# A change to a kernel

A Trainium2 kernel in raw Bass for eight cores. Each change is traced through the code before it is run; then its result is given, and at the end why.

## The inputs

The reference program's inputs, by name, type and shape, before any split over the cores:

~~~text
L0_attn_hidden_states: float32 [2, 4096, 2048]
L0_attn_Wq: float32 [2048, 2048]
L0_attn_Wk: float32 [2048, 512]
L0_attn_Wv: float32 [2048, 512]
L0_attn_Wo: float32 [2048, 2048]
L0_ffn_gate_w: int32 [8192, 2048]
L0_ffn_gate_scale: float32 [8192]
L0_ffn_up_w: int32 [8192, 2048]
L0_ffn_up_scale: float32 [8192]
L0_ffn_down_w: int32 [2048, 8192]
L0_ffn_down_scale: float32 [2048]
~~~

## The kernel

This version passes the check below. Parts that the changes do not touch are left out, as marked.

~~~python
import contextlib
import numpy as np
import ml_dtypes
import concourse.bass as bass
import concourse.mybir as mybir
from concourse.bass_utils import run_bass_kernel_spmd
F32 = mybir.dt.float32
BF16 = mybir.dt.bfloat16
F16 = mybir.dt.float16
I32 = mybir.dt.int32
U16 = mybir.dt.uint16
AF = mybir.ActivationFunctionType
ALU = mybir.AluOpType
AX = mybir.AxisListType
B, S, D = 2, 4096, 2048
HQ, HKV, HD = 16, 4, 128
NCORES = 8
T = 1024
HALO = 512
TK = T + HALO
KC = D // 128
IC = 8192 // 128
NQT = T // 128
EPS = 1e-5
BIG = 1.0e30
HALF = 32
NP = IC // 2
HP = NP // 2
FIN = 12
NIT = HQ * NQT
NPR = 8
LAG = 13
PLAG = 11
NQU = 28
SB0 = 16512
KB = 1024
def build_nc():
    nc = bass.Bass("TRN2", target_bir_lowering=False)
    x_own = nc.dram_tensor("x_own", [KC, 128, T], F32, kind="ExternalInput")
    x_halo = nc.dram_tensor("x_halo", [128, KC * HALO], F32, kind="ExternalInput")
    x_res = nc.dram_tensor("x_res", [NQT, 128, D], F32, kind="ExternalInput")
    masks = nc.dram_tensor("masks", [128, 512], BF16, kind="ExternalInput")
    later = nc.dram_tensor("later", [128, 128], U16, kind="ExternalInput")
    parts = nc.dram_tensor("parts", [128, 1024], BF16, kind="ExternalInput")
    wq_os = nc.dram_tensor("wq_os", [HQ, 128, 2048], F32, kind="ExternalInput")
    wk_os = nc.dram_tensor("wk_os", [HKV, 128, 2048], F32, kind="ExternalInput")
    wv_ks = nc.dram_tensor("wv_ks", [KC, 128, 512], F32, kind="ExternalInput")
    wo_bs = nc.dram_tensor("wo_bs", [4, 128, HQ * 512], F32, kind="ExternalInput")
    wg_is = nc.dram_tensor("wg_is", [IC, 128, 2048], I32, kind="ExternalInput")
    wu_is = nc.dram_tensor("wu_is", [IC, 128, 2048], I32, kind="ExternalInput")
    wd_bs = nc.dram_tensor("wd_bs", [4, 16, 128, 2048], I32, kind="ExternalInput")
    gu_scl = nc.dram_tensor("gu_scl", [128, 128], F32, kind="ExternalInput")
    d_scl = nc.dram_tensor("d_scl", [128, D], F32, kind="ExternalInput")
    ident = nc.dram_tensor("ident", [128, 128], BF16, kind="ExternalInput")
    y1s = nc.dram_tensor("y1s", [NQT, 128, D], F32)
    y_out = nc.dram_tensor("y", [NQT, 128, D], F32, kind="ExternalOutput")
    def at(name, cols, dt, off):
        return nc.alloc_sbuf_tensor_at(name, [128, cols], dt, offset=SB0 + off)
    xo = at("xo", KC * T, BF16, 0)
    xh = at("xh", KC * HALO, BF16, 32 * KB)
    wv = at("wv", KC * 512, BF16, 48 * KB)
    wk = at("wk", HKV * 2048, BF16, 64 * KB)
    vT = at("vT", 12 * 512, BF16, 80 * KB)
# ... lines 64 to 79 left out
    Sx = [at(f"Sx{i}", D, F32, s_off[i] * KB) for i in range(NQT)]
    yA, yC = at("yA", KC * 512, F16, 80 * KB), at("yC", KC * 512, F16, 96 * KB)
    yT3, yT2, yT4 = [at(n, 8 * 512, F16, o * KB) for n, o in (("yT3", 32), ("yT2", 48), ("yT4", 40))]
    y1b = [at(f"y1b{i}", D, F16, (112, 116, 40, 44)[i % 4] * KB) for i in range(8)]
    raw_off = [136, 140, 144, 148, 160, 164, 112, 116]
    raw = [at(f"raw{i}", 2048, F16, raw_off[i] * KB) for i in range(8)]
# ... lines 86 to 114 left out
    def hcols(c, a, n):
        return ht[c // 4][:, T * (c % 4) + a:T * (c % 4) + a + n]
    with contextlib.ExitStack() as ctx:
        ps = [ctx.enter_context(nc.psum_tensor(f"ps{i}", [128, 1024], F32)) for i in range(4)]
        def bank(b):
            return ps[b // 2][:, 512 * (b % 2):512 * (b % 2) + 512]
        def sem(name):
            return ctx.enter_context(nc.semaphore(name))
        ld_xv = [sem(f"ld_xv{k}") for k in range(KC)]
        ld_wk = [[sem(f"ld_wk{g}_{q}") for g in range(3)] for q in range(2)]
        ld_halo = [sem(f"ld_halo{c}") for c in range(2)]
# ... lines 126 to 129 left out
        ld_xr = [[sem(f"ld_xr{b}_{i}") for i in range(2)] for b in range(1, 4)]
        ld_tr = [sem(f"ld_tr{i}") for i in range(NQT)]
        ld_gu = [sem(f"ld_gu{i}") for i in range(8)]
        ld_wd = [sem(f"ld_wd{i}") for i in range(4)]
# ... lines 134 to 144 left out
        ld_pt = [sem(f"ld_pt{i}") for i in range(8)]
        ve_wo, ve_bn, ve_ag, ve_eps, ve_rs, ve_nm, ve_y7 = (sem("ve_wo"), sem("ve_bn"), sem("ve_ag"), sem("ve_eps"),
                                                            sem("ve_rs"), sem("ve_nm"), sem("ve_y7"))
        ve_t3, ve_t2, ve_t4, ve_t1, ve_cw, ve_s = (sem("ve_t3"), sem("ve_t2"), sem("ve_t4"), sem("ve_t1"),
                                                   sem("ve_cw"), sem("ve_s"))
        ve_b, ve_u2, ve_u3, ve_c21, ve_u4, ve_c22, ve_c12 = (sem("ve_b"), sem("ve_u2"), sem("ve_u3"), sem("ve_c21"),
                                                             sem("ve_u4"), sem("ve_c22"), sem("ve_c12"))
        ve_h, ve_cd, ve_dx, ve_da, ve_cf = sem("ve_h"), sem("ve_cd"), sem("ve_dx"), sem("ve_da"), sem("ve_cf")
        ac_p, ac_exp, ac_q, ac_sd, ac_y1, ac_cw, ac_a, ac_sil, ac_yn = (
            sem("ac_p"), sem("ac_exp"), sem("ac_q"), sem("ac_sd"), sem("ac_y1"), sem("ac_cw"), sem("ac_a"),
            sem("ac_sil"), sem("ac_yn"))
        ve_fx, ve_fa, ve_fb, ve_fg, ve_fr, ve_fn, ve_y2 = (
# ... lines 157 to 159 left out
        def qunit(u):
            if u < 4:
                return u, 1
            return 4 + (u - 4) // 8 * 4 + u % 4, (u - 4) // 4 % 2
        Q2, Q3, Q1, Q4 = 0, 2, 4, 6
        def rslot(p, m, r):
            return 4 * (p % 2) + 2 * r + m
        def cslot(p, q, m):
            return (8 * p + q + m) % 12
        def cfree(e, p, k):
            c = 8 * p + k
            if c >= 12:
                q, kk = (c - 12) // 8, (c - 12) % 8
                e.wait_ge(pe_m, 14 * q + (4, 5, 6, 7, 10, 11, 12, 13)[kk] + 1)
            elif k in (2, 3) or c >= 6:
                e.wait_ge(pe_wo, 32)
        def wpos(b, j):
            if (b, j) == (0, 7):
                return 9
            if b == 1 and j < 2:
                return 7 + j
            return 8 * b + j
# ... lines 182 to 184 left out
        WA = 32
        NW = len(slabs)
        @block.tensor
        def _(t):
            def free(b, r):
                if r == 2 or r == 3:
                    t.wait_ge(ve_p, 8 * (r - 1) + b + 1)
                elif b % 2 == 0:
                    t.wait_ge(ve_p, (0, 4, 0, 0, 24)[r] + b // 2 + 1)
                else:
                    t.wait_ge(ac_p, (0, 4, 0, 0, 8)[r] + b // 2 + 1)
# ... lines 196 to 214 left out
            for c in range(4):
                t.wait_ge(ld_halo[c // 2], 32)
                for j in range(8):
                    if c == 0:
                        free(j, 3)
                    for k in range(4 * c, 4 * c + 4):
                        xk = xh[:, HALO * k:HALO * k + HALO]
                        if j < 4:
                            mm = t.matmul(bank(j), xk[:, 128 * j:128 * j + 128], wv[:, 512 * k:512 * k + 512],
                                          start=(k == 0), stop=(k == KC - 1))
                        else:
                            mm = t.matmul(bank(j), wk[:, 2048 * (j - 4) + 128 * k:2048 * (j - 4) + 128 * k + 128], xk,
                                          start=(k == 0), stop=(k == KC - 1))
                    if c == 3:
                        mm.then_inc(pe_p, 1)
            for hh in range(4):
                t.wait_ge(ld_wq[hh], 16)
                free(hh, 4)
                for k in range(KC):
                    mm = t.matmul(bank(hh), wq[hh][:, 128 * k:128 * k + 128], xo[:, T * k:T * k + 512],
                                  start=(k == 0), stop=(k == KC - 1))
                mm.then_inc(pe_p, 1)
            def values(m):
                g, qt = m // 8, m % 8
                t.wait_ge(ve_part, 2 * m + 2)
                if m >= 2:
                    t.wait_ge(ac_pv, m - 1)
                for b in range(5):
                    vo = 512 * (qt + b) + 128 * g
                    mm = t.matmul(bank(6 + m % 2), vT[:, vo:vo + 128],
                                  pT[m % 3][:, 512 * b:512 * b + 512], start=(b == 0), stop=(b == 4))
                mm.then_inc(pe_pv, 1)
# ... lines 247 to 262 left out
            for n in range(NIT + 16):
# ... lines 264 to 293 left out
                if n < 4 * NQU:
# ... lines 295 to 300 left out
                    for k in range(4 * (n % 4), 4 * (n % 4) + 4):
                        mm = t.matmul(bank(4 + u % 2), wq[h % 12][:, 128 * k:128 * k + 128],
                                      xo[:, T * k + 512 * tt:T * k + 512 * tt + 512],
                                      start=(k == 0), stop=(k == KC - 1))
                    if n % 4 == 3:
                        mm.then_inc(pe_q, 1)
# ... lines 307 to 324 left out
            def empty(p, x):
                if p % HP == 0 and x < 8:
                    if p == 0:
                        t.wait_ge(ve_wo, 24 + x + 1)
                    else:
                        t.wait_ge(ve_dx, 24 + x + 1)
                    return
                q, y = (14 * p + x - 8) // 14, (14 * p + x - 8) % 14
                reader = (ac_a, ve_b, ve_u2, ve_u3, ve_c21, ve_c22, ve_c12)[y // 2]
                t.wait_ge(reader, 2 * q + y % 2 + 1)
            def product(p, x, w, y):
                for k in range(8):
                    mm = t.matmul(bank((14 * p + x) % 8), w[:, 128 * k:128 * k + 128],
                                  y[:, 512 * k:512 * k + 512], start=(k == 0), stop=(k == 7))
                mm.then_inc(pe_m, 1)
            def pair(p):
                for m in range(2):
                    t.wait_ge(ac_cw, 2 * p + m + 1)
                    empty(p, m)
                    if p == 0 and m == 0:
                        for j in range(4):
                            t.wait_ge(ld_tr[j], 16)
                    product(p, m, raw[rslot(p, m, 0)][:, 0:1024], yA[:, 0:4096])
                for m in range(2):
# ... lines 349 to 368 left out
                for m in range(2):
                    t.wait_ge(ve_s, 8 * p + m + 1)
                    empty(p, 10 + m)
                    if p == 0 and m == 0:
                        t.wait_ge(ve_t1, 1)
                    product(p, 10 + m, cmb[cslot(p, Q1, m)], yC[:, 0:4096])
                for m in range(2):
                    t.wait_ge(ve_s, 8 * p + 6 + m + 1)
                    empty(p, 12 + m)
                    if p == 0 and m == 0:
                        for j in range(4, NQT):
                            t.wait_ge(ld_tr[j], 16 if j < NQT - 1 else 32)
                    product(p, 12 + m, cmb[cslot(p, Q4, m)], yC[:, 4096:8192])
            def down(lo, hi, q):
                for d in range(lo, hi):
# ... lines 384 to 441 left out
        def slab_read(e, w):
            d, _, _ = slabs[w]
            if w == first_slab[d] + len(stages[d][2]) - 1:
                e.wait_ge(pe_dt, 8 * d + 8)
            else:
                e.wait_ge(pe_wd, w + 1 - d)
        @block.vector
        def _(v):
            def cen2(p, m):
                r = rslot(p, m, 1)
                v.wait_ge(ld_gu[r], 16 * (p // 2 + 1))
                v.tensor_scalar(raw[r][:, :], raw[r][:, :], -128.0, None, ALU.add).then_inc(ve_cw, 1)
            def quarter(p, m, i, k):
                return raw[rslot(p, m, i - 1)][:, 1024 * (k - 1):1024 * k]
            def sum1(p, m):
                v.wait_ge(ve_cw, 2 * p + m + 1)
                cfree(v, p, Q1 + m)
                if p > 0:
                    v.wait_ge(ve_s, 8 * p)
                v.tensor_tensor(cmb[cslot(p, Q1, m)][:, :], quarter(p, m, 2, 1), quarter(p, m, 2, 2),
                                ALU.add).then_inc(ve_s, 1)
            def sum2(p, m):
                v.wait_ge(ac_cw, 2 * p + m + 1)
                v.wait_ge(ve_s, 8 * p + m + 1)
                cfree(v, p, Q2 + m)
                v.tensor_tensor(cmb[cslot(p, Q2, m)][:, :], cmb[cslot(p, Q1, m)][:, :], quarter(p, m, 1, 1),
                                ALU.subtract).then_inc(ve_s, 1)
            def sum3(p, m):
                cfree(v, p, Q3 + m)
                v.tensor_tensor(cmb[cslot(p, Q3, m)][:, :], quarter(p, m, 1, 1), quarter(p, m, 2, 1),
                                ALU.subtract).then_inc(ve_s, 1)
            def sum4(p, m):
                v.wait_ge(ve_s, 8 * p + 2 + m + 1)
                cfree(v, p, Q4 + m)
                v.tensor_tensor(cmb[cslot(p, Q4, m)][:, :], quarter(p, m, 1, 2), cmb[cslot(p, Q2, m)][:, :],
                                ALU.subtract).then_inc(ve_s, 1)
            def cen_wd(w):
                v.wait_ge(ld_wd[w % 4], 16 * (w // 4 + 1))
                v.tensor_scalar(wd[w % 4][:, :], wd[w % 4][:, :], -128.0, None, ALU.add).then_inc(ve_cd, 1)
            def cen_wf(n):
                v.wait_ge(ld_wf[n // 6], 96)
                v.tensor_scalar(wdf[n][:, :], wdf[n][:, :], -128.0, None, ALU.add).then_inc(ve_cf, 1)
# ... lines 484 to 515 left out
            def add_wo(b, j):
                if b == 0:
                    v.wait_ge(ld_xr0[j], 16)
                else:
                    v.wait_ge(ld_xr[b - 1][j // 4], 64)
                v.wait_ge(pe_wo, wpos(b, j) + 1)
                sl = Sx[j][:, 512 * b:512 * b + 512]
                v.tensor_tensor(sl, sl, bank(j if b > 0 else 4 + j % 2), ALU.add).then_inc(ve_wo, 1)
            def far_keys(m):
                for r in range(4):
                    v.wait_ge(ld_pt[4 * (m % 2) + r], 16 * (m // 2 + 1))
                if m >= 3:
                    v.wait_ge(pe_pv, m - 2)
                v.tensor_tensor(pT[m % 3][:, 0:512], pT[m % 3][:, 2048:2560], prt[:, 512:1024],
                                ALU.mult).then_inc(ve_part, 1)
            def own_keys(m):
                v.wait_ge(ve_part, 2 * m + 1)
                v.tensor_tensor(pT[m % 3][:, 2048:2560], pT[m % 3][:, 2048:2560], prt[:, 0:512],
                                ALU.mult).then_inc(ve_part, 1)
# ... lines 535 to 582 left out
                v.reciprocal(rs1[n][:, :], sd[n][:, :]).then_inc(ve_rs, 1)
                v.wait_ge(ve_rs, n + 1)
                v.scalar_tensor_tensor(nm1[n][:, :], mv[n][:, 0:1], -1.0, rs1[n][:, :], ALU.mult,
                                       ALU.mult).then_inc(ve_nm, 1)
            v.wait_ge(ve_nm, NQT)
            v.wait_ge(ld_tr[NQT - 5], 16)
            v.tensor_scalar(y1b[NQT - 1][:, 1024:2048], Sx[NQT - 1][:, 1024:2048], rs1[NQT - 1][:, :], nm1[NQT - 1][:, :],
                            ALU.mult, ALU.add).then_inc(ve_y7, 1)
            def tok(buf, j):
                return buf.rearrange("p (k q) -> p k q", k=8)[:, :, 128 * j:128 * j + 128]
            yB11, yB21 = yA[:, 0:4096], yA[:, 4096:8192]
            yB12, yB22 = yC[:, 0:4096], yC[:, 4096:8192]
            def t3_t2(j):
                v.wait_ge(ld_tr[4 + j], 16 if j < 3 else 32)
                v.tensor_tensor(tok(yT3[:, :], j), tok(yB22, j), tok(yB12, j), ALU.subtract).then_inc(ve_t3, 1)
                v.wait_ge(ve_t3, j + 1)
                if j == 0:
                    for i in range(4):
                        v.wait_ge(ld_tr[i], 16)
                v.tensor_tensor(tok(yT2[:, :], j), tok(yT3[:, :], j), tok(yB11, j), ALU.add).then_inc(ve_t2, 1)
            def c11(p, m):
                v.wait_ge(pe_m, 14 * p + 2 + m + 1)
                v.wait_ge(ac_a, 2 * p + m + 1)
                if p > 0:
                    if m == 0:
                        v.wait_ge(ac_sil, 4 * p - 3)
                    else:
                        v.wait_ge(ve_h, 4 * p - 3)
                if p == HP:
                    v.wait_ge(st_yb[0], 256)
                v.tensor_tensor(rb[m][:, :], ra[m][:, :], bank((14 * p + 2 + m) % 8), ALU.add).then_inc(ve_b, 1)
            def u2(p, m):
                v.wait_ge(pe_m, 14 * p + 4 + m + 1)
                v.wait_ge(ve_b, 2 * p + m + 1)
                v.tensor_tensor(ra[m][:, :], ra[m][:, :], bank((14 * p + 4 + m) % 8), ALU.add).then_inc(ve_u2, 1)
            def u3(p, m):
                v.wait_ge(pe_m, 14 * p + 6 + m + 1)
                v.wait_ge(ve_u2, 2 * p + m + 1)
                if p > 0:
                    if m == 0:
                        v.wait_ge(ac_sil, 4 * p - 1)
                    else:
                        v.wait_ge(ve_h, 4 * p - 1)
                if p == HP:
                    v.wait_ge(st_yb[1], 256)
                v.tensor_tensor(rc[m][:, :], ra[m][:, :], bank((14 * p + 6 + m) % 8), ALU.add).then_inc(ve_u3, 1)
            def c21(p, m):
                v.wait_ge(pe_m, 14 * p + 8 + m + 1)
                v.wait_ge(ve_u3, 2 * p + m + 1)
                if p > 0:
                    if m == 0:
                        v.wait_ge(ac_sil, 4 * p - 2)
                    else:
                        v.wait_ge(ve_h, 4 * p - 2)
                v.tensor_tensor(rd[m][:, :], rc[m][:, :], bank((14 * p + 8 + m) % 8),
                                ALU.subtract).then_inc(ve_c21, 1)
            def u4_c22(p, m):
                v.wait_ge(pe_m, 14 * p + 10 + m + 1)
                v.wait_ge(ve_u3, 2 * p + m + 1)
                v.tensor_tensor(ra[m][:, :], ra[m][:, :], bank((14 * p + 10 + m) % 8), ALU.add).then_inc(ve_u4, 1)
                v.wait_ge(ve_c21, 2 * p + m + 1)
                v.tensor_tensor(rc[m][:, :], rc[m][:, :], bank((14 * p + 10 + m) % 8), ALU.add).then_inc(ve_c22, 1)
            def c12(p, m):
                v.wait_ge(pe_m, 14 * p + 12 + m + 1)
                v.wait_ge(ve_u4, 2 * p + m + 1)
                v.tensor_tensor(ra[m][:, :], ra[m][:, :], bank((14 * p + 12 + m) % 8), ALU.add).then_inc(ve_c12, 1)
            def hprod(p, x):
                i, tt = ((2 * p, 0), (2 * p + 1, 0), (2 * p + 1, 1), (2 * p, 1))[x]
                v.wait_ge(ac_sil, 4 * p + x + 1)
                if x == 0:
                    v.wait_ge(ve_b, 2 * p + 2)
                elif x == 1:
                    v.wait_ge(ve_c21, 2 * p + 2)
                elif x == 2:
                    v.wait_ge(ve_c22, 2 * p + 2)
                else:
                    v.wait_ge(ve_c12, 2 * p + 2)
                src = (rb, rd, rc, ra)[x][1][:, :]
                if x == 0 and p in (0, 2, 4):
                    v.wait_ge(st_sp[p // 4], (64, 80, 96)[p // 2])
                v.scalar_tensor_tensor(hcols(i % HALF, 512 * tt, 512), src, gus[:, 64 + i:65 + i],
                                       sil[x % 2][:, :], ALU.mult, ALU.mult).then_inc(ve_h, 1)
            def hpair(p, slab):
                more = p + 1 < NP
                c11(p, 0)
                c11(p, 1)
                hprod(p, 0)
                if more:
                    cen2(p + 1, 0)
                    cen2(p + 1, 1)
                u2(p, 0)
                if more:
                    sum1(p + 1, 0)
                u2(p, 1)
                if more:
                    sum1(p + 1, 1)
                u3(p, 0)
                if more:
                    sum2(p + 1, 0)
                u3(p, 1)
                if more:
                    sum2(p + 1, 1)
                c21(p, 0)
                if more:
                    sum3(p + 1, 0)
                c21(p, 1)
                if more:
                    sum3(p + 1, 1)
                hprod(p, 1)
                if more:
                    sum4(p + 1, 0)
                u4_c22(p, 0)
                if more:
                    sum4(p + 1, 1)
                u4_c22(p, 1)
                hprod(p, 2)
                if slab is not None:
                    cen_wd(slab)
                    cen_wd(slab + 1)
                c12(p, 0)
                c12(p, 1)
                hprod(p, 3)
            def first_pair():
                t3_t2(0)
                t3_t2(1)
                sum3(0, 0)
                sum3(0, 1)
                t3_t2(2)
                t3_t2(3)
                v.wait_ge(pe_wo, 32)
                v.wait_ge(ve_t2, 4)
                v.tensor_tensor(yT4[:, :], yT2[:, :], yB21, ALU.subtract).then_inc(ve_t4, 1)
                c11(0, 0)
                c11(0, 1)
                v.wait_ge(ve_t3, 4)
                v.tensor_tensor(yB12, yB12, yB11, ALU.subtract).then_inc(ve_t1, 1)
                sum4(0, 0)
                sum4(0, 1)
                v.wait_ge(ld_scl, 16)
                hprod(0, 0)
                for m in range(2):
                    u2(0, m)
                for m in range(2):
                    u3(0, m)
                for m in range(2):
                    c21(0, m)
                hprod(0, 1)
                for m in range(2):
                    u4_c22(0, m)
                hprod(0, 2)
                for m in range(2):
                    c12(0, m)
                hprod(0, 3)
                for m in range(2):
                    cen2(1, m)
                for m in range(2):
                    sum1(1, m)
                for m in range(2):
                    sum2(1, m)
                for m in range(2):
                    sum3(1, m)
                for m in range(2):
                    sum4(1, m)
            def evac(d, j, b):
                v.wait_ge(pe_dt, 8 * d + j + 1)
                if 8 * d + j >= 2:
                    v.wait_ge(ve_da, 8 * d + j - 1)
                v.tensor_tensor(tmp[j % 2][:, :], bank(j), dsc[:, 512 * b:512 * b + 512],
                                ALU.mult).then_inc(ve_dx, 1)
            def accum(d, j, b):
                v.wait_ge(ve_dx, 8 * d + j + 1)
                if d < 4:
                    v.wait_ge(ac_yn, 8 * d + j + 1)
                    sl = ybk[j][:, :]
                else:
                    v.wait_ge(ld_sy[b], 128)
                    sl = Sy[j][:, 512 * b:512 * b + 512]
                v.tensor_tensor(sl, sl, tmp[j % 2][:, :], ALU.add).then_inc(ve_da, 1)
            def down(lo, hi):
                end = first_slab[hi - 1] + len(stages[hi - 1][2])
                nxt = first_slab[lo] + 2
                for d in range(lo, hi):
                    _, b, ss = stages[d]
                    last = first_slab[d] + len(ss) - 1
                    while nxt <= min(last + 1, end - 1):
                        cen_wd(nxt)
                        nxt += 1
                    if d == lo:
                        v.wait_ge(ve_h, 4 * HP if lo == 0 else 4 * NP)
                        v.wait_ge(ld_dsc, 16)
                    evac(d, 0, b)
                    for j in range(1, 8):
                        evac(d, j, b)
                        accum(d, j - 1, b)
                        if j == 4 and nxt < end:
                            cen_wd(nxt)
                            nxt += 1
                    accum(d, 7, b)
                    if d in (4, 6):
                        for n in range(3 * d - 12, 3 * d - 6):
                            cen_wf(n)
            first_pair()
            for p in range(1, HP):
                hpair(p, 0 if p == HP - 1 else None)
            down(0, 4)
            for p in range(HP, NP):
                hpair(p, WA if p == NP - 1 else None)
            down(4, 8)
            NF = 4 * NQT
            def stats(n):
                j, b = n // 4, n % 4
                v.wait_ge(po_fa, n + 1)
                dst = bsl if j == NQT - 1 else bst[j]
                v.bn_stats(dst[:, 6 * b:6 * b + 6], Sy[j][:, 512 * b:512 * b + 512]).then_inc(ve_fb, 1)
            def norm(j):
                v.wait_ge(ve_fb, 4 * j + 4 if j < NQT - 1 else 4 * j + 5)
                v.bn_aggr(mv[j][:, :], bst[j][:, :] if j < NQT - 1 else bsl[:, :]).then_inc(ve_fg, 1)
                v.wait_ge(ac_fs, j + 1)
                v.reciprocal(rs[j][:, :], sd[j][:, :]).then_inc(ve_fr, 1)
                v.wait_ge(ve_fr, j + 1)
                v.scalar_tensor_tensor(nm[j][:, :], mv[j][:, 0:1], -1.0, rs[j][:, :], ALU.mult,
                                       ALU.mult).then_inc(ve_fn, 1)
            for n in range(NF - 1):
                j, b = n // 4, n % 4
                v.wait_ge(pe_f, n + 1)
                if n == 0:
                    v.wait_ge(ve_da, 64)
                if n >= 4:
                    v.wait_ge(po_fa, n - 3)
                v.tensor_tensor(tmf[n % 4][:, :], bank(4 * (j % 2) + b), dsc[:, 512 * b:512 * b + 512],
                                ALU.mult).then_inc(ve_fx, 1)
                if n >= 1:
                    stats(n - 1)
                    if b == 0:
                        norm(j - 1)
            last = Sy[NQT - 1]
            v.wait_ge(po_fa, NF - 4)
            for q in range(2):
                a = 1536 + 256 * q
                tq = tmf[3][:, 256 * q:256 * q + 256]
                v.wait_ge(pe_f, NF + q)
                v.tensor_tensor(tq, bank(7 - 7 * q)[:, 0:256], dsc[:, a:a + 256],
                                ALU.mult).then_inc(ve_fx, 1)
                v.wait_ge(ve_fx, NF + q)
                v.tensor_tensor(last[:, a:a + 256], last[:, a:a + 256], tq, ALU.add).then_inc(ve_fa, 1)
                v.wait_ge(ve_fa, q + 1)
                v.bn_stats(bsl[:, 18 + 6 * q:24 + 6 * q], last[:, a:a + 256]).then_inc(ve_fb, 1)
                if q == 0:
                    stats(NF - 2)
            norm(NQT - 1)
            v.wait_ge(ve_fn, NQT)
            for a in (0, 512, 1024):
                yl = last[:, a:a + 512]
                v.tensor_scalar(yl, yl, rs[NQT - 1][:, :], nm[NQT - 1][:, :], ALU.mult, ALU.add).then_inc(ve_y2, 1)
        @block.scalar
        def _(s):
            for j in range(1, 8, 2):
                s.wait_ge(pe_p, j + 1)
                s.copy(pv[j][:, :], bank(j)).then_inc(ac_p, 1)
            for j in range(1, 8, 2):
                s.wait_ge(pe_p, 8 + j + 1)
                s.copy(pk[j][:, :], bank(j)).then_inc(ac_p, 1)
            for j in (1, 3):
                s.wait_ge(pe_p, 32 + j + 1)
                s.copy(vT[:, 512 * j:512 * j + 512], bank(j)).then_inc(ac_p, 1)
            for g in (1, 3):
                s.wait_ge(pe_p, 36 + g + 1)
                s.copy(kT[:, TK * g:TK * g + HALO], bank(4 + g)).then_inc(ac_p, 1)
            for hh in (1, 3):
                s.wait_ge(pe_p, 40 + hh + 1)
                s.activation(qT[0][:, T * hh:T * hh + 512], bank(hh), AF.Copy, bias=0.0,
                             scale=-1.0 / HD).then_inc(ac_p, 1)
            def attn_out(m):
                g, qt = m // 8, m % 8
                s.wait_ge(pe_pv, m + 1)
                out = attn[:, T * 4 * g:T * 4 * g + 4 * T].rearrange("p (h q) -> p h q", h=4)
                s.copy(out[:, :, 128 * qt:128 * qt + 128],
                       bank(6 + m % 2).rearrange("p (h q) -> p h q", h=4)).then_inc(ac_pv, 1)
            for n in range(NIT + 14):
                if n > LAG and n % 4 == (LAG + 1) % 4 and n - LAG - 1 < NIT - 4:
                    attn_out((n - LAG - 1) // 4)
                if n >= NIT:
                    continue
                if n >= 4 and n % 4 == 0 and n <= 4 * NQU:
                    u = n // 4 - 1
                    h, tt = qunit(u)
                    s.wait_ge(pe_q, u + 1)
                    s.activation(qT[(h // 4) % 2][:, T * (h % 4) + 512 * tt:T * (h % 4) + 512 * tt + 512],
                                 bank(4 + u % 2), AF.Copy, bias=0.0, scale=-1.0 / HD).then_inc(ac_q, 1)
                s.wait_ge(ve_min, n + 1)
                if n >= NPR:
                    s.wait_ge(ld_pt[n % 8], 16 * (n // 8))
                s.activation(prb[n % NPR][:, :], bank(n % 3), AF.Exp, bias=mins[n % 8][:, :],
                             scale=-1.0, accum_out=sums[n % 8][:, :]).then_inc(ac_exp, 1)
            attn_out(NIT // 4 - 1)
            def spill(j):
                s.dma_start(y1s[j, :, :], Sx[j][:, :]).then_inc(st_sp[min(j // 2, 1)], 16)
            def cen1(p, m):
                r = rslot(p, m, 0)
                s.wait_ge(ld_gu[r], 16 * (p // 2 + 1))
                s.activation(raw[r][:, :], raw[r][:, :], AF.Copy, bias=-128.0, scale=1.0).then_inc(ac_cw, 1)
            def spill_block(j, b):
                s.dma_start(y1s[j, :, 512 * b:512 * b + 512], Sx[j][:, 512 * b:512 * b + 512]).then_inc(st_sp[0], 16)
            for b in range(3):
                s.wait_ge(ve_wo, wpos(b, 0) + 1)
                spill_block(0, b)
            cen1(0, 0)
            cen1(0, 1)
            s.wait_ge(ve_eps, 1)
            for n in range(NQT):
                s.wait_ge(ve_ag, n + 1)
                s.activation(sd[n][:, :], mv[n][:, 1:2], AF.Sqrt, bias=eps[:, :]).then_inc(ac_sd, 1)
                if n == 0:
                    spill_block(0, 3)
                s.wait_ge(ve_nm, n + 1)
                if n >= 4:
                    s.wait_ge(ld_tr[n - 4], 16)
                e = D if n < NQT - 1 else 1024
                s.activation(y1b[n][:, 0:e], Sx[n][:, 0:e], AF.Identity, bias=nm1[n][:, :],
                             scale=rs1[n][:, :]).then_inc(ac_y1, 1)
            s.wait_ge(ld_scl, 16)
            def copy_a(p, m):
                s.wait_ge(pe_m, 14 * p + m + 1)
                if p > 0:
                    if m == 0:
                        s.wait_ge(ac_sil, 4 * p)
                    else:
                        s.wait_ge(ve_h, 4 * p)
                if p == HP:
                    s.wait_ge(st_yb[0], 256)
                s.copy(ra[m][:, :], bank((14 * p + m) % 8)).then_inc(ac_a, 1)
            def sil_of(p, x):
                i = 2 * p + (0, 1, 1, 0)[x]
                s.wait_ge((ve_b, ve_c21, ve_c22, ve_c12)[x], 2 * p + 1)
                src = (rb, rd, rc, ra)[x][0][:, :]
                if 4 * p + x >= 2:
                    s.wait_ge(ve_h, 4 * p + x - 1)
                if p == HP and x == 0:
                    s.wait_ge(ve_da, 32)
                s.activation(sil[x % 2][:, :], src, AF.Silu, bias=0.0, scale=gus[:, i:i + 1]).then_inc(ac_sil, 1)
            def spair(p):
                copy_a(p, 0)
                copy_a(p, 1)
                if 0 < p < NP - 1:
                    cen1(p + 1, 0)
                sil_of(p, 0)
                if 0 < p < NP - 1:
                    cen1(p + 1, 1)
                if p == 0:
                    s.wait_ge(st_sp[0], 64)
                    spill(1)
                if 1 <= p <= 3:
                    spill(2 * p)
                    spill(2 * p + 1)
                sil_of(p, 1)
                if p == 0:
                    cen1(1, 0)
                    cen1(1, 1)
                sil_of(p, 2)
                sil_of(p, 3)
            for p in range(HP):
                spair(p)
            for d in range(4):
                s.wait_ge(ld_yb, 128 * (d + 1))
                for j in range(NQT):
                    s.activation(ybk[j][:, :], ybk[j][:, :], AF.Identity, bias=nm1[j][:, :],
                                 scale=rs1[j][:, :]).then_inc(ac_yn, 1)
            for p in range(HP, NP):
                spair(p)
            for j in range(NQT):
                s.wait_ge(ve_fg, j + 1)
                s.activation(sd[j][:, :], mv[j][:, 1:2], AF.Sqrt, bias=eps[:, :]).then_inc(ac_fs, 1)
                s.wait_ge(ve_fn, j + 1)
                for a, e in ((0, 1024), (1024, 2048)) if j < NQT - 1 else ((1536, 2048),):
                    yl = Sy[j][:, a:e]
                    s.activation(yl, yl, AF.Identity, bias=nm[j][:, :], scale=rs[j][:, :]).then_inc(ac_y2, 1)
                    if j == NQT - 1:
                        s.wait_ge(ac_y2, 2 * j + 1)
                        s.dma_start(y_out[j, :, a:e], yl).then_inc(st_y, 16)
        @block.gpsimd
        def _(g):
            for q in range(2):
                for k in range(8 * q, 8 * q + 8):
                    g.dma_start(wv[:, 512 * k:512 * k + 512], wv_ks[k, :, :]).then_inc(ld_xv[k], 16)
                    g.dma_start(xo[:, T * k:T * k + T], x_own[k, :, :]).then_inc(ld_xv[k], 16)
                for i in range(HKV):
                    a = 1024 * q
                    g.dma_start(wk[:, 2048 * i + a:2048 * i + a + 1024],
                                wk_os[i, :, a:a + 1024]).then_inc(ld_wk[q][min(i, 2)], 16)
            for i in range(4):
                g.dma_start(xh[:, 4 * HALO * i:4 * HALO * i + 4 * HALO],
                            x_halo[:, 4 * HALO * i:4 * HALO * i + 4 * HALO]).then_inc(ld_halo[i // 2], 16)
            for h in range(8):
                g.dma_start(wq[h][:, :], wq_os[h, :, :]).then_inc(ld_wq[h], 16)
            g.wait_ge(pe_p, 40)
            for h in range(8, 12):
                g.dma_start(wq[h][:, :], wq_os[h, :, :]).then_inc(ld_wq[h], 16)
            def xr(b, j):
                g.dma_start(Sx[j][:, 512 * b:512 * b + 512],
                            x_res[j, :, 512 * b:512 * b + 512]).then_inc(ld_xr0[j] if b == 0 else ld_xr[b - 1][j // 4], 16)
            for n in range(NIT):
                g.wait_ge(ve_rec, n + 1)
                g.tensor_scalar(prb[n % NPR][:, :], prb[n % NPR][:, :], rec[n % 8][:, :], 1.0, ALU.mult,
                                ALU.mult).then_inc(po_nm, 1)
                if n % 8 == 6 and n < 32:
                    c = n // 8
                    g.dma_start(wo[1][:, 2048 * c:2048 * c + 2048],
                                wo_bs[1, :, 2048 * c:2048 * c + 2048]).then_inc(ld_wo[1], 16)
                if n % 8 == 6 and 32 <= n < 64:
                    h = 12 + n // 8 - 4
                    g.wait_ge(pe_q, 4)
                    g.dma_start(wq[h - 12][:, :], wq_os[h, :, :]).then_inc(ld_wq[h - 12], 16)
                if n in (66, 72, 78, 84):
                    c = (n - 66) // 6
                    g.dma_start(wo[0][:, 2048 * c:2048 * c + 2048],
                                wo_bs[0, :, 2048 * c:2048 * c + 2048]).then_inc(ld_wo[0], 16)
                if n % 3 == 1 and 88 <= n < 112:
                    g.wait_ge(pe_q, 20)
                    xr((n - 88) // 6, (n - 88) // 3 % 2)
                if 113 <= n < 119:
                    g.wait_ge(pe_q, NQU)
                    xr(0, n - 111)
            for j in range(2, NQT):
                xr(1, j)
            def gu(p, x):
                src = wg_is if x % 2 == 0 else wu_is
                r = 4 * (p % 2) + x
                g.dma_start(raw[r][:, :], src[2 * p + x // 2, :, :]).then_inc(ld_gu[r], 16)
            g.wait_ge(pe_pv, 32)
            for i in range(8):
                g.wait_ge(ld_pt[i], 256)
            for b in range(2, 4):
                g.wait_ge(pe_wo, (10, 16)[b - 2])
                for c in range(4):
                    g.dma_start(wo[b % 2][:, 2048 * c:2048 * c + 2048],
                                wo_bs[b, :, 2048 * c:2048 * c + 2048]).then_inc(ld_wo[b % 2], 16)
                for j in range(2, NQT):
                    xr(b, j)
                if b == 2:
                    for x in range(4):
                        gu(0, x)
            g.wait_ge(pe_wo, 32)
            for j in range(NQT):
                g.wait_ge(ld_tr[j], 16 if j < NQT - 1 else 32)
            for x in range(4):
                gu(1, x)
            def first_free(p):
                g.wait_ge(pe_m, 14 * p + 4)
                g.wait_ge(ve_s, 8 * p + 8)
            def second_free(p):
                g.wait_ge(pe_m, 14 * p + 10)
            def wds(w):
                if w >= 4:
                    slab_read(g, w - 4)
                _, b, sl = slabs[w]
                g.dma_start(wd[w % 4][:, :], wd_bs[b, sl, :, :]).then_inc(ld_wd[w % 4], 16)
            for p in range(HP - 1):
                first_free(p)
                gu(p + 2, 0)
                gu(p + 2, 1)
                second_free(p)
                gu(p + 2, 2)
                gu(p + 2, 3)
            first_free(HP - 1)
            wds(0)
            wds(1)
            second_free(HP - 1)
            for w in range(2, WA):
                wds(w)
            for x in range(4):
                slab_read(g, WA - 4 + x)
                gu(HP + 1, x)
            for p in range(HP, NP - 2):
                first_free(p)
                gu(p + 2, 0)
                gu(p + 2, 1)
                second_free(p)
                gu(p + 2, 2)
                gu(p + 2, 3)
            def wfs(n):
                g.dma_start(wdf[n][:, :], wd_bs[n // 3, 13 + n % 3, :, :]).then_inc(ld_wf[n // 6], 16)
            first_free(NP - 2)
            wfs(0)
            wfs(1)
            second_free(NP - 2)
            wfs(2)
            wfs(3)
            g.wait_ge(pe_m, 14 * (NP - 1))
            wfs(4)
            wfs(5)
            first_free(NP - 1)
            wds(WA)
            wds(WA + 1)
            second_free(NP - 1)
            wds(WA + 2)
            wds(WA + 3)
            for w in range(WA + 4, NW):
                wds(w)
                if WA + 10 <= w < WA + 16:
                    wfs(w - WA - 4)
            for n in range(4 * NQT - 1):
                j, b = n // 4, n % 4
                sl = Sy[j][:, 512 * b:512 * b + 512]
                g.wait_ge(ve_fx, n + 1)
                g.tensor_tensor(sl, sl, tmf[n % 4][:, :], ALU.add).then_inc(po_fa, 1)
        @block.sync
        def _(sy):
            sy.wait_ge(ld_xv[KC - 1], 32)
            sy.dma_start(msk[:, :], masks[:, :]).then_inc(ld_msk, 16)
            sy.dma_start(idn[:, :], ident[:, :]).then_inc(ld_msk, 16)
            sy.dma_start(ltr[:, :], later[:, :]).then_inc(ld_msk, 16)
            sy.dma_start(prt[:, :], parts[:, :]).then_inc(ld_msk, 16)
            for n in range(NIT):
                m = n // 4
                sy.wait_ge(po_nm, n + 1)
                if m >= 3:
                    sy.wait_ge(pe_pv, m - 2)
                out = pT[m % 3][:, :].rearrange("p (b h q) -> p b h q", b=5, h=4)
                sy.dma_start_transpose(out[:, 1:5, n % 4, :], prb[n % NPR][:, :]).then_inc(ld_pt[n % 8], 16)
            sy.wait_ge(pe_pv, 32)
            for i in range(8):
                sy.wait_ge(ld_pt[i], 256)
            sy.dma_start(gus[:, :], gu_scl[:, :]).then_inc(ld_scl, 16)
            for j in range(NQT - 1):
                dst = (yA if j < 4 else yC)[:, :].rearrange("p (k q) -> p k q", k=KC)
                sy.wait_ge(ac_y1, j + 1)
                sy.dma_start_transpose(dst[:, :, 128 * (j % 4):128 * (j % 4) + 128], y1b[j][:, :]).then_inc(ld_tr[j], 16)
            dst = yC[:, :].rearrange("p (k q) -> p k q", k=KC)
            sy.wait_ge(ac_y1, NQT)
            sy.dma_start_transpose(dst[:, 0:8, 384:512], y1b[NQT - 1][:, 0:1024]).then_inc(ld_tr[NQT - 1], 16)
            sy.wait_ge(ve_y7, 1)
            sy.dma_start_transpose(dst[:, 8:16, 384:512], y1b[NQT - 1][:, 1024:2048]).then_inc(ld_tr[NQT - 1], 16)
            sy.dma_start(dsc[:, :], d_scl[:, :]).then_inc(ld_dsc, 16)
            for j in range(2):
                sy.wait_ge(st_sp[j], (80, 96)[j])
            sy.wait_ge(pe_m, 14 * HP)
            sy.wait_ge(ac_sil, 4 * HP)
            sy.wait_ge(ve_h, 4 * HP)
            for d in range(4):
                for j in range(NQT):
                    if d > 0:
                        sy.wait_ge(st_yb[j // 4], 64 * d)
                    sy.dma_start(ybk[j][:, :], y1s[j, :, 512 * d:512 * d + 512]).then_inc(ld_yb, 16)
                for j in range(NQT):
                    sy.wait_ge(ve_da, 8 * d + j + 1)
                    sy.dma_start(y1s[j, :, 512 * d:512 * d + 512], ybk[j][:, :]).then_inc(st_yb[j // 4], 16)
            for j in range(2):
                sy.wait_ge(st_yb[j], 256)
            sy.wait_ge(pe_m, 14 * NP)
            sy.wait_ge(ac_sil, 4 * NP)
            sy.wait_ge(ve_h, 4 * NP)
            for b in range(4):
                for j in range(NQT):
                    sy.dma_start(Sy[j][:, 512 * b:512 * b + 512],
                                 y1s[j, :, 512 * b:512 * b + 512]).then_inc(ld_sy[b], 16)
            for j in range(NQT - 1):
                for q in range(2):
                    sy.wait_ge(ac_y2, 2 * j + q + 1)
                    sy.dma_start(y_out[j, :, 1024 * q:1024 * q + 1024],
                                 Sy[j][:, 1024 * q:1024 * q + 1024]).then_inc(st_y, 16)
            for q in range(3):
                sy.wait_ge(ve_y2, q + 1)
                sy.dma_start(y_out[NQT - 1, :, 512 * q:512 * q + 512],
                             Sy[NQT - 1][:, 512 * q:512 * q + 512]).then_inc(st_y, 16)
            sy.wait_ge(st_y, 16 * (2 * NQT + 2))
    return nc
def _prep_shared(inp):
    Wq = np.asarray(inp["L0_attn_Wq"])
    Wk = np.asarray(inp["L0_attn_Wk"])
    Wv = np.asarray(inp["L0_attn_Wv"])
    Wo = np.asarray(inp["L0_attn_Wo"])
    Wg = np.asarray(inp["L0_ffn_gate_w"])
    Wu = np.asarray(inp["L0_ffn_up_w"])
    Wd = np.asarray(inp["L0_ffn_down_w"])
    gs = np.asarray(inp["L0_ffn_gate_scale"])
    us = np.asarray(inp["L0_ffn_up_scale"])
    ds = np.asarray(inp["L0_ffn_down_scale"])
    def oslab(W, oc):
        return np.ascontiguousarray(W.reshape(KC, 128, oc, 128).transpose(2, 1, 0, 3).reshape(oc, 128, KC * 128))
    def islab(W):
        return np.ascontiguousarray(W.reshape(IC, 128, KC, 128).transpose(0, 3, 2, 1).reshape(IC, 128, KC * 128))
    wo_bs = np.ascontiguousarray(Wo.reshape(HQ, 128, 4, 512).transpose(2, 1, 0, 3).reshape(4, 128, HQ * 512))
    wd_bs = np.ascontiguousarray(
        Wd.reshape(4, 512, 16, 4, 128).transpose(0, 2, 4, 3, 1).reshape(4, 16, 128, 2048))
    gu_scl = np.ascontiguousarray(np.concatenate([gs.reshape(IC, 128).T, us.reshape(IC, 128).T], axis=1))
    d_scl = np.ascontiguousarray(np.broadcast_to(ds[None, :], (128, D)))
    a = np.arange(128)
    later = (a[None, :] > a[:, None]).astype(np.uint16)
    parts = np.tile(np.stack([later.T == 0, later.T == 1])[:, :, None, :], (1, 1, 4, 1))
    parts = np.ascontiguousarray(parts.transpose(1, 0, 2, 3).reshape(128, 1024)).astype(ml_dtypes.bfloat16)
    return dict(wq_os=oslab(Wq, HQ), wk_os=oslab(Wk, HKV), wv_ks=np.ascontiguousarray(Wv.reshape(KC, 128, 512)),
                wo_bs=wo_bs, wg_is=islab(Wg), wu_is=islab(Wu), wd_bs=wd_bs, gu_scl=gu_scl, d_scl=d_scl,
                ident=np.eye(128).astype(ml_dtypes.bfloat16), later=later, parts=parts)
def _mk_masks(part):
    return np.full((128, 512), BIG if part == 0 else 0.0, np.float32).astype(ml_dtypes.bfloat16)
def _prep_core(x, c):
    b, part = c // 4, c % 4
    tok0 = T * part
    xb = np.asarray(x)[b]
    x_res = np.ascontiguousarray(xb[tok0:tok0 + T].reshape(NQT, 128, D))
    x_own = np.ascontiguousarray(xb[tok0:tok0 + T].T.reshape(KC, 128, T))
    halo = np.zeros((HALO, D), np.float32)
    if part:
        halo[:] = xb[tok0 - HALO:tok0]
    x_halo = np.ascontiguousarray(halo.T.reshape(KC, 128, HALO).transpose(1, 0, 2).reshape(128, KC * HALO))
    return dict(x_own=x_own, x_res=x_res, x_halo=x_halo, masks=_mk_masks(part))
def kernel(**inputs):
    shared = _prep_shared(inputs)
    x = inputs["L0_attn_hidden_states"]
    in_maps = []
    for c in range(NCORES):
        m = dict(shared)
        m.update(_prep_core(x, c))
        in_maps.append(m)
    nc = build_nc()
    res = run_bass_kernel_spmd(nc, in_maps, core_ids=list(range(NCORES)))
    out = np.empty((B, S, D), np.float32)
    for c in range(NCORES):
        b, part = c // 4, c % 4
        out[b, T * part:T * part + T, :] = np.asarray(res.results[c]["y"]).reshape(T, D)
    return out
~~~

## The check

Each version is built for the chip and then run in the instruction-level simulator with its race detector on. The run must end, and the outputs must be finite and agree with the reference within bounds. A version can fail by a data race, a semaphore race, a deadlock, NaN or inf, wrong values, a read of memory that it has not written, or a refusal by the build. The simulator fills memory that was never written with NaN and refuses most reads of bytes that still belong to an earlier tile.

## Change 1, to the kernel above

~~~diff
--- before.py
+++ after.py
@@ -705,10 +705,10 @@
             def first_pair():
                 t3_t2(0)
                 t3_t2(1)
+                t3_t2(2)
+                t3_t2(3)
                 sum3(0, 0)
                 sum3(0, 1)
-                t3_t2(2)
-                t3_t2(3)
                 v.wait_ge(pe_wo, 32)
                 v.wait_ge(ve_t2, 4)
                 v.tensor_tensor(yT4[:, :], yT2[:, :], yB21, ALU.subtract).then_inc(ve_t4, 1)
@@ -900,6 +900,9 @@
                 e = D if n < NQT - 1 else 1024
                 s.activation(y1b[n][:, 0:e], Sx[n][:, 0:e], AF.Identity, bias=nm1[n][:, :],
                              scale=rs1[n][:, :]).then_inc(ac_y1, 1)
+            s.wait_ge(ac_y1, NQT)
+            s.dma_start_transpose(yC[:, :].rearrange("p (k q) -> p k q", k=KC)[:, 0:8, 384:512],
+                                  y1b[NQT - 1][:, 0:1024]).then_inc(ld_tr[NQT - 1], 16)
             s.wait_ge(ld_scl, 16)
             def copy_a(p, m):
                 s.wait_ge(pe_m, 14 * p + m + 1)
@@ -1016,11 +1019,14 @@
                 for c in range(4):
                     g.dma_start(wo[b % 2][:, 2048 * c:2048 * c + 2048],
                                 wo_bs[b, :, 2048 * c:2048 * c + 2048]).then_inc(ld_wo[b % 2], 16)
+                if b == 3:
+                    gu(0, 2)
+                    gu(0, 3)
                 for j in range(2, NQT):
                     xr(b, j)
                 if b == 2:
-                    for x in range(4):
-                        gu(0, x)
+                    gu(0, 0)
+                    gu(0, 1)
             g.wait_ge(pe_wo, 32)
             for j in range(NQT):
                 g.wait_ge(ld_tr[j], 16 if j < NQT - 1 else 32)
@@ -1108,8 +1114,6 @@
                 sy.wait_ge(ac_y1, j + 1)
                 sy.dma_start_transpose(dst[:, :, 128 * (j % 4):128 * (j % 4) + 128], y1b[j][:, :]).then_inc(ld_tr[j], 16)
             dst = yC[:, :].rearrange("p (k q) -> p k q", k=KC)
-            sy.wait_ge(ac_y1, NQT)
-            sy.dma_start_transpose(dst[:, 0:8, 384:512], y1b[NQT - 1][:, 0:1024]).then_inc(ld_tr[NQT - 1], 16)
             sy.wait_ge(ve_y7, 1)
             sy.dma_start_transpose(dst[:, 8:16, 384:512], y1b[NQT - 1][:, 1024:2048]).then_inc(ld_tr[NQT - 1], 16)
             sy.dma_start(dsc[:, :], d_scl[:, :]).then_inc(ld_dsc, 16)
~~~

### Trace

1. The hunks in order.
- `first_pair`: `t3_t2(2)` and `t3_t2(3)` now precede `sum3(0, 0)` and `sum3(0, 1)`. This touches yT3, yT2, cmb, ve_t3, ve_t2 and ve_s.
- Scalar: after the y1b loop, a wait on ac_y1 for 8, then a transpose of y1b[7] columns 0:1024 into yC, incrementing ld_tr[7].
- Pool: `gu(0, 2)` and `gu(0, 3)` move from the b=2 trip to the b=3 trip, before `xr(3, j)`. This touches raw[2], raw[3], ld_gu[2] and ld_gu[3].
- Sync: the same transpose and its ac_y1 wait are removed.

2. Does the vector reorder lose a guard? `sum3` calls `cfree(v, p, Q3 + m)`, with c = 2, 3, which waits pe_wo 32. Trips 2 and 3 now run ahead of that wait. However, `v.wait_ge(ve_nm, NQT)` already stands earlier on this engine, and those statistics follow the 32 `ve_wo` results, the last of which waits pe_wo 32. Trips 0 and 1 write other columns of the same yT3 and yT2. Writing before the explicit wait is therefore covered by the ve_nm chain.

3. Counts after the reorder: ve_t3 reaches 1, 2, 3, 4 in the order of j, so `v.wait_ge(ve_t3, j + 1)` still holds its own write. ve_s receives sum3 as its fifth and sixth increments, still before sum4. `sum4` waits ve_s 3 and 4, the sum2 results. No value changes its meaning.

4. Can the reorder form a cycle? `t3_t2(3)` waits ld_tr[7] at 32. One half comes from scalar after eight y1b writes, which need ve_nm up to 8 and ld_tr[0..3]. The other half comes from sync after ve_y7. Both vector signals precede `first_pair`, and neither transpose needs sum3. Part of `pair` is left out, but these producers do not wait on pe_m. The chain ends.

5. Who orders the new scalar transpose? Source columns 0:1024 of y1b[7] are written by scalar itself, and ac_y1 at 8 marks the eighth completion. The slot at 44 KB was y1b[3]'s; the loop waited ld_tr[3] for n=7. Destination yC blocks 0:8, columns 384:512, do not meet the sync half, blocks 8:16. Earlier owners of yC: scalar's waits on ld_tr[0..3] follow sync's `pe_pv` 32 and `ld_pt` 256 waits. No byte is left unordered.

6. Is ld_tr[7] ambiguous with two queues? Increments are 16 + 16. Its printed waiters, `t3_t2(3)`, `pair(0)` and Pool before `gu(1, x)`, all ask 32, the total. The Trainium skill's DMA page warns that partial values do not identify bytes; no printed waiter uses one here. yT4, which covers 40 to 48 KB and so y1b[6] and y1b[7], waits ve_t2 4, which follows ld_tr[6] and the full ld_tr[7].

7. What did sync lose? Its second-half transpose now waits only ve_y7. That half is written only by vector, after ld_tr[3], and scalar writes y1b[7] only to column 1024. The ac_y1 wait guarded only the moved transfer. Operands keep f16 and shape [128, 1024] into [128, 8, 128], on a scalar queue that the skill allows for DMA transposes.

8. Are two transposing streams in flight? Sync issues j=6 after ac_y1 7 and then the second half after ve_y7; scalar issues after ac_y1 8. Nothing makes either wait for the other's completion. The Trainium skill's DMA page says that such streams can silently corrupt both outputs on the chip. This is a genuine hardware hazard. It does not arise from overlapping bytes or from a semaphore, and the printed check does not say that the simulator reproduces it. It stays open as the main risk.

9. Does the delayed raw load starve anyone? `cen2(0, m)` waits ld_gu[2 + m] at 16; its call for p=0 is in the left-out vector lines. Pool now needs pe_wo 16 rather than 10. The `wo_tile` lines are partly left out, so that position cannot be followed. On Pool itself, nothing before `gu(0, 2)` depends on raw, and `xr(3, j)` still follows. Loading raw[2] and raw[3] later only relaxes reuse of 144 and 148 KB. `cen1(0, m)` uses raw[0] and raw[1], still issued at b=2.

10. Forecast: memory order, counts and progress hold on the printed lines. The riskiest new access is scalar's write into yC, closed by ac_y1 8, the ld_tr[0..3] chain and the 32-count waits. The unserialized crossbar streams weaken confidence; a pass is somewhat more likely than a failure.

Verdict before the run: it passes the check (chance of passing: 60 in 100).

### Result

The version failed with a data race.

~~~text
RaceCondition: Serialization hazard (transpose DMA then transpose DMA): the earlier instruction completes at semaphore $159 >= 16 and engine Activation has only waited for $159 >= 0 when the current instruction issues; two descriptor streams (different issuing engines or SWDGE queues) may have crossbar transposes in flight at the same time. On trn2 both complete with status ok while whole source rows can land in the wrong columns of both destinations. Make that engine wait for the value the earlier instruction completes at, its full completion count: a smaller count, or waiting only until the earlier instruction has issued, is not enough.
Earlier instruction:
I-16846 :  SP DmaTransposeAnt out=[dt.float16@yC_105_set:[[8192, 128], [512, 16], [1, 128]]] in=[dt.float16@y1b4_113_set:[[2048, 128], [1, 2048]]] tile_src_rows=16 tile_src_cols=128  update:S[ld_tr4]+=16
Current instruction:
I-14854 : ACT DmaTransposeAnt out=[dt.float16@yC_105_set+384:[[8192, 128], [512, 8], [1, 128]]] in=[dt.float16@y1b7_116_set:[[2048, 128], [1, 1024]]] tile_src_rows=16 tile_src_cols=128  update:S[ld_tr7]+=16
~~~

## Trying a fix

Step 8 found this: `ld_tr4` is SP's 16-row transpose of `y1b4`, current is Activation's `y1b7` half. Scalar must wait for `ld_tr[4]` to `ld_tr[6]`, beyond `ld_tr[0..3]`. Conversely, SP's second half needs scalar's completion: `ld_tr[7]` at 16, unambiguous before SP's own increment.

~~~diff
--- before.py
+++ after.py
@@ -902,4 +902,6 @@
                              scale=rs1[n][:, :]).then_inc(ac_y1, 1)
             s.wait_ge(ac_y1, NQT)
+            for j in range(4, NQT - 1):
+                s.wait_ge(ld_tr[j], 16)
             s.dma_start_transpose(yC[:, :].rearrange("p (k q) -> p k q", k=KC)[:, 0:8, 384:512],
                                   y1b[NQT - 1][:, 0:1024]).then_inc(ld_tr[NQT - 1], 16)
@@ -1116,4 +1118,5 @@
             dst = yC[:, :].rearrange("p (k q) -> p k q", k=KC)
             sy.wait_ge(ve_y7, 1)
+            sy.wait_ge(ld_tr[NQT - 1], 16)
             sy.dma_start_transpose(dst[:, 8:16, 384:512], y1b[NQT - 1][:, 1024:2048]).then_inc(ld_tr[NQT - 1], 16)
             sy.dma_start(dsc[:, :], d_scl[:, :]).then_inc(ld_dsc, 16)
~~~

The transposes now run as SP j=0 to 6, scalar's half, then SP's half, with a full completion between streams. SP's attention transposes precede `ld_tr[0]` through its `ld_pt` waits at 256. No cycle forms, because the `ac_y1` signals precede scalar's new waits. Remaining risks are the detector's treatment of that indirect order and the delayed `gu(0, 2)` and `gu(0, 3)` against left-out vector lines. A pass is likely. Chance of passing: 85 in 100.

The patched version passed the check.

The pass confirms the chain in both directions, not either wait alone; the patched version was not run on a chip. It cures the fault and keeps the transpose on scalar. It gives up overlap: scalar stands until `ld_tr[6]` is full, and SP holds its second half until scalar's half has landed. One reading was wrong: "16-row transpose" takes `tile_src_rows=16`, the tile's rows, for the transfer's; `y1b4` is read over 128 partitions.

## Why change 1 failed

The rule is stated by the message and by the Trainium skill's DMA page: transposes issued from SP and from ACT are two streams, and the later stream's first must wait for the full completion count of the earlier one. Disjoint destinations do not help. Before the change SP issued all of these transposes, so there was one stream and no such wait was needed. On a chip the fault could be silent wrong rows.

The trace in hindsight. Step 8 went wrong in its weighing. It found the hazard, "Nothing makes either wait for the other's completion", and then left it as an open risk under a forecast of a pass, because the printed check "does not say that the simulator reproduces it". The check has a race detector, and that silence was no ground for a forecast of a pass. It also named only j = 6 and the second half on the sync side, though the scalar loop's waits stop at ld_tr[3].

Step 5's "No byte is left unordered" and step 7's remark that the scalar queue may issue DMA transposes concern bytes and legality; neither settles stream order. The last step then closed the new access with "ac_y1 8, the ld_tr[0..3] chain and the 32-count waits"; the printed 32-count waits are on vector, Pool and, for `pair(0)`, tensor, so none holds scalar. The trace named no other fault, and none showed once the two streams were ordered.

To carry over. When a change moves a DMA transpose from one issuing engine to another, check that the new issuer waits for the full completion count of every earlier transpose of the other queue that may be in flight, and that the old queue's next transpose waits for the full completion count of the moved one, even where the buffers are disjoint.
